# A change to a kernel

A Trainium2 kernel in raw Bass. Each change is traced through the code before it is run; then its result is given, and at the end why.

## The inputs

From the reference program:

~~~python
kernel_name = 'mk_adj_ffn_d4_adj_r2_f04b1a'
~~~

The reference program's inputs, by name, type and shape:

~~~text
x: float32 [16, 512, 128]
adj: int32 [16, 512, 512]
L0_gnn_Wq: float32 [128, 128]
L0_gnn_bq: float32 [128]
L0_gnn_Wk: float32 [128, 128]
L0_gnn_bk: float32 [128]
L0_gnn_Wv: float32 [128, 128]
L0_gnn_bv: float32 [128]
L0_gnn_Wo: float32 [128, 128]
L0_gnn_bo: float32 [128]
L0_ffn_W_ih: float32 [512, 128]
L0_ffn_W_hh: float32 [512, 128]
L0_ffn_b_ih: float32 [512]
L0_ffn_b_hh: float32 [512]
L0_ffn_W_lin: float32 [2, 128]
L0_ffn_b_lin: float32 [2]
L0_ffn_fw_att: float32 [1, 128]
L0_ffn_bw_att: float32 [1, 128]
L1_gnn_Wqkv: float32 [384, 128]
L1_gnn_bqkv: float32 [384]
L1_gnn_Wo: float32 [128, 128]
L1_gnn_bo: float32 [128]
L1_gnn_ln1_g: float32 [128]
L1_gnn_ln1_b: float32 [128]
L1_gnn_W1: float32 [512, 128]
L1_gnn_b1: float32 [512]
L1_gnn_W2: float32 [128, 512]
L1_gnn_b2: float32 [128]
L1_gnn_ln2_g: float32 [128]
L1_gnn_ln2_b: float32 [128]
L1_ffn_attention_mask: float32 [8, 1, 1, 2048]
L1_ffn_wr: float32 [128, 1]
L1_ffn_br: float32 [1]
L1_ffn_w1: float32 [128, 512]
L1_ffn_b1: float32 [512]
L1_ffn_w2: float32 [512, 128]
L1_ffn_b2: float32 [128]
L2_gnn_W: float32 [128, 128]
L2_gnn_a: float32 [256]
L2_ffn_Wr: float32 [128, 8]
L2_ffn_br: float32 [8]
L2_ffn_ln_g: float32 [8, 128]
L2_ffn_ln_b: float32 [8, 128]
L2_ffn_W1: float32 [8, 128, 512]
L2_ffn_b1: float32 [8, 512]
L2_ffn_W2: float32 [8, 512, 128]
L2_ffn_b2: float32 [8, 128]
L3_gnn_W: float32 [128, 128]
L3_gnn_a: float32 [1, 256]
L3_ffn_ln1_w: float32 [128]
L3_ffn_ln2_w: float32 [128]
L3_ffn_wq: float32 [128, 128]
L3_ffn_wk: float32 [64, 128]
L3_ffn_wv: float32 [64, 128]
L3_ffn_wo: float32 [128, 128]
L3_ffn_router_w: float32 [8, 128]
L3_ffn_w1: float32 [8, 341, 128]
L3_ffn_w2: float32 [8, 128, 341]
L3_ffn_w3: float32 [8, 341, 128]
~~~

## The kernel

This version passes the check below. Parts that the changes do not touch are left out, as marked.

~~~python
from contextlib import ExitStack
import numpy as np
import concourse.bass as bass
from concourse import mybir
F32 = mybir.dt.float32
BF16 = mybir.dt.bfloat16
I32 = mybir.dt.int32
ALU = mybir.AluOpType
ACT = mybir.ActivationFunctionType
AX = mybir.AxisListType
P = 128
B = 16
N = 512
D = 128
T = N // P
BIG = 1e30
E_ = 8
# ... lines 18 to 40 left out
        for n, after in zip(numbers, numbers[1:] + [None]):
# ... lines 42 to 46 left out
    def __init__(self, engine, sem, base=0):
        self.engine, self.sem, self.base, self.n = engine, sem, base, 0
# ... lines 49 to 219 left out
def mha_stage(core, k, tag, heads, head_dim, groups, scale, out_res, sym=False, rope=False, from_xn=False, route=None):
    nc = core.nc
    with ExitStack() as ctx:
# ... lines 223 to 257 left out
        route_ps = m.ps("route")
        count_ps = route_ps[:, T * E_:]
# ... lines 260 to 264 left out
        S = {n: m.sem(n) for n in names + Router.NAMES}
        router = Router(m, core, route, S, False)
        if rope:
            at = {"rows": 0, "early": (2, 3, 4, 5), "values": 3, "back": 7, "ctx": 10, "out": 12, "v": 13}
        else:
            at = {"values": 3, "back": 5, "ctx": 8, "out": 10, "v": 11, "late": (12, 13), "rows": 20, "early": (22, 24),
# ... lines 271 to 289 left out
        def _(pool):
# ... lines 291 to 301 left out
            def graph(b, s, first=False, last=False):
                if rope:
# ... lines 304 to 308 left out
                    if b >= 6:
                        router.landed(pool, (b - 6) // 2, b % 2)
# ... lines 311 to 333 left out
            router.constants(pool)
            normalise(0)
            for b in range(B + 5):
# ... lines 337 to 340 left out
                if b >= 5:
                    half = (b - 5) % 2 * T
                    router.scatter(pool, (b - 5) // 2, range(half, half + T))
                if b % 2 and 0 <= (b - 3) // 2 < B // 2:
                    pool.wait_ge(S["tail"], (b - 1) * (2 * T + 3))
                    router.scales(pool, (b - 3) // 2)
        @block.tensor
        def _(pe):
# ... lines 349 to 409 left out
            def values(b, k, s):
                t = ORDER[k]
                own = slice(t * P, (t + 1) * P)
                done = b * (items // 2) + 2 * (k + 1) + 1
                if k == 0:
                    pe.wait_ge(S["v_ready"], b + 1 + 1)
                    pe.wait_ge(S["oT_ready"], b + 1)
                pe.wait_ge(S["probT_act"], done)
                pe.wait_ge(S["probT_dve"], done)
                for u in range(keys(t)):
                    for j in range(4):
                        last = pe.matmul(o_ps[0][32 * j:32 * j + 32, own], v32[s][:, u, j, :], probT[:, j, u, own],
                                         start=(u == 0), stop=(u == t))
                last.then_inc(S["pv_done"], 1)
# ... lines 424 to 441 left out
            def graph(b, s, first=False, last=False):
                for n in range(items):
                    scores(b, s, n)
                    if n == at["values"] and not first:
                        values(b - 1, T - 1, 1 - s)
                    if n > 4 and n % 4 == at["values"]:
                        values(b, n // 4 - 1, s)
# ... lines 449 to 452 left out
                    if not first:
                        if n == at["back"]:
# ... lines 455 to 473 left out
            def route_turn(x):
                if x:
                    pe.wait_ge(S["r_taken"], x)
                if x >= 2 and x % 2 == 0:
                    pe.wait_ge(S["r_marked"], x // 2)
                router.turn(pe, x, route_ps)
            def route_count(g):
                pe.wait_ge(S["r_taken"], 2 * (g + 1))
                router.count_picked(pe, g, count_ps)
            def routing(p, n):
                if p % 2 and 0 <= (p - 3) // 2 < B // 2:
                    if n in (4, 10):
                        route_turn(p - 3 + n // 10)
                    if n in (7, 13):
                        router.rate(pe, p - 3 + n // 10, route_ps)
# ... lines 489 to 499 left out
            values(B - 1, T - 1, (B - 1) % 2)
# ... lines 501 to 507 left out
        def _(act):
# ... lines 509 to 542 left out
            def routing(p, n):
                if p % 2 and 0 <= (p - 3) // 2 < B // 2:
                    if n in (2, 6):
                        router.normal(act, p - 3 + n // 6)
                    if n in (5, 11):
                        router.take_turned(act, p - 3 + n // 11, route_ps)
                    if n == 15:
                        router.exponents(act, (p - 3) // 2)
            def graph(b, s, first=False, last=False):
                for n in range(items):
# ... lines 553 to 562 left out
                    if not first:
                        if n == at["values"] + 1:
# ... lines 565 to 570 left out
                    if n == at["values"] + 4 * T + 1:
# ... lines 572 to 591 left out
        def _(dve):
# ... lines 593 to 694 left out
            def routing(p, n):
                if p % 2 and 0 <= (p - 3) // 2 < B // 2:
                    if n in (8, 14):
                        router.take(dve, p - 3 + n // 14, route_ps)
                    if n == 14:
                        router.lower_logits(dve, (p - 3) // 2)
                elif p % 2 == 0 and 0 <= (p - 4) // 2 < B // 2:
                    g = (p - 4) // 2
                    if n == 0:
                        router.weigh(dve, g)
                    elif n == 1:
                        router.compare(dve)
                    elif n == 2:
                        router.order_picks(dve)
                    elif n == 3:
                        router.set_gates(dve)
                    elif n == 6:
                        router.find_places(dve, g, count_ps)
                    elif n == 7:
                        router.fill_rows(dve, g)
            def graph(b, s, first=False, last=False):
                dve.wait_ge(S["adj_free"], 1 if rope else b + 1)
                for n in range(items):
# ... lines 718 to 730 left out
                    if not first:
                        if n == at["back"] + 1:
# ... lines 733 to 749 left out
            router.begin(dve)
# ... lines 751 to 769 left out
            router.table(dve)
def attn_stage(core, k, tag, out_res, sym=False):
# ... lines 772 to 780 left out
    with ExitStack() as ctx:
# ... lines 782 to 817 left out
        S = {n: m.sem(n) for n in names}
# ... lines 819 to 824 left out
        def need(engine, sem, count):
            if not isinstance(count, int) or count > 0:
                engine.wait_ge(S[sem], count)
                if not isinstance(count, int) and engine.engine in (nc.gpsimd.engine, nc.sync.engine):
                    apart(engine, core)
# ... lines 830 to 989 left out
        def _(pe):
# ... lines 991 to 1056 left out
            def values(b, s, quad):
                g, u = quad // 4, quad % 4
                if u == 0:
                    need(pe, "v_ready", b + 1)
                    need(pe, "oT_ready", 2 * b + g)
                need(pe, "prob_ready", ITEMS * b + 4 * quad + 4)
                for j in range(4):
                    last = pe.matmul(o_ps[32 * j:32 * j + 32, :], v32[s][:, u, 4 * g + j, :], prob[:, (4 * quad + j) % RING, :],
                                     start=(u == 0), stop=(u == T - 1))
                last.then_inc(S["pv_done"], 1)
# ... lines 1067 to 1083 left out
            def period(b, s, has_t, has_s, prep, tail):
                for n in range(ITEMS):
# ... lines 1086 to 1089 left out
                    if n % 4 == 2:
                        if n == 2 and tail:
                            values(b - 1, 1 - s, 7)
                        if n >= 6 and has_t:
                            values(b, s, n // 4 - 1)
# ... lines 1095 to 1268 left out
def lstm_stage(core, k):
# ... lines 1270 to 1283 left out
    with ExitStack() as ctx:
# ... lines 1285 to 1297 left out
        exponent, limit = m.sb("exponent", [P, 1], I32), m.sb("limit", [P, 1], I32)
# ... lines 1299 to 1311 left out
        forward, both = m.sb("forward", [P, 1]), m.sb("both", [P, 1])
# ... lines 1313 to 1325 left out
        S = {n: m.sem(n) for n in names}
# ... lines 1327 to 1488 left out
        def _(dve):
# ... lines 1490 to 1540 left out
            setup.step(dve.tensor_tensor(exponent[:, :], widest[:, :].bitcast(I32), limit[:, :], ALU.bitwise_and))
            setup.settle()
            setup.step(dve.tensor_scalar(power[:, :], exponent[:, :], -1.0, 255 * BIT, ALU.mult, ALU.add))
# ... lines 1544 to 1663 left out
def ffn1_stage(core, k):
    nc = core.nc
    H = 4
    with ExitStack() as ctx:
# ... lines 1668 to 1684 left out
        S = {n: m.sem(n) for n in names}
# ... lines 1686 to 1772 left out
        def _(dve):
# ... lines 1774 to 1777 left out
            def take(b, s):
                chain = Chain(dve, S["take_chain"], b * T)
                dve.wait_ge(S["out_done"], b + 1)
                o = out_ps[s][:, :].rearrange("p (t d) -> p t d", t=T)
                dve.wait_ge(S["biased"], b + 1)
                dve.tensor_tensor(r[s][:, :, :], o, y_biased[s][:, :, :], ALU.add).then_inc(S["out_taken"], 1)
                dve.wait_ge(S["out_taken"], b + 1 + 2)
                for t in range(T):
                    chain.step(dve.bn_stats(six[:, t, :], r[s][:, t, :]))
                chain.settle()
                for t in range(T):
                    ins = dve.bn_aggr(rstat[s][:, t, :], six[:, t, :])
                ins.then_inc(S["r_ready"], 1)
# ... lines 1791 to 1803 left out
            def graph(b, s, first=False, last=False):
                take(b, s)
# ... lines 1806 to 1811 left out
    def __init__(self, m, core, S, source, shifted=True):
        self.core, self.S, self.source, self.shifted = core, S, source, shifted
# ... lines 1814 to 1827 left out
        S, xn = self.S, self.xn[b % 3][:, :, :]
# ... lines 1829 to 1836 left out
def pairs(engine, graph, first=0, last=B):
# ... lines 1838 to 1853 left out
        S = {n: m.sem(n) for n in names}
# ... lines 1855 to 1858 left out
        earlier, later = m.sb("earlier", [P, T, N], BF16), m.sb("later", [P, T, N], BF16)
# ... lines 1860 to 2013 left out
class Router:
    NAMES = ["r_zero", "r_const", "r_scale", "r_scaled", "r_rows", "r_turned", "r_xT", "r_rated", "r_taken", "r_low", "r_exp", "r_picked",
             "r_counted", "r_chain", "r_marked", "r_table"]
    CONSTANTS = 10
    R = 2 * T
    def __init__(self, m, core, k, S, renorm, each=2):
        self.core, self.k, self.S, self.renorm, self.each = core, k, S, renorm, each
# ... lines 2021 to 2024 left out
        self.scale, self.inner, self.back, self.shift = (m.sb(f"r_{n}", [P, B, T]) for n in ("scale", "inner", "back", "shift"))
# ... lines 2026 to 2044 left out
        if renorm:
            self.mine, self.taken = m.sb("r_mine", [P, TILES, E_]), m.sb("r_taken", [P, TILES, E_])
# ... lines 2047 to 2049 left out
        S = self.S
# ... lines 2051 to 2068 left out
    def scales(self, pool, g):
        S = self.S
# ... lines 2071 to 2080 left out
        scale, inner, back, shift = (t[:, these, :] for t in (self.scale, self.inner, self.back, self.shift))
        if self.renorm:
# ... lines 2083 to 2096 left out
            chain.step(pool.tensor_tensor(back, arg, inner, ALU.mult))
# ... lines 2098 to 2110 left out
    def scatter(self, pool, g, rows):
        s = g % RING
        pool.wait_ge(self.S["r_marked"], g + 1)
# ... lines 2114 to 2121 left out
    def normal(self, act, b):
        S = self.S
        g, i = b // 2, b % 2
        s = g % RING
        act.wait_ge(S["r_scaled"], b // self.each + 1)
        if g >= RING:
            act.wait_ge(self.sent[s], 16 * 2 * self.R * (g // RING))
        for t in range(T):
            how = {"bias": self.shift[:, b, t:t + 1]} if self.renorm else {}
            ins = act.activation(self.rows[s][:, i * T + t, 0:D], self.source[:, b, t, :], ACT.Identity,
                                 scale=self.scale[:, b, t:t + 1], **how)
        ins.then_inc(S["r_rows"], 1)
    def take_turned(self, act, b, bank):
        act.wait_ge(self.S["r_turned"], b + 1)
        if b:
            act.wait_ge(self.S["r_rated"], b)
        else:
            act.wait_ge(self.core.params_in[self.k], 16)
        if self.renorm:
            ins = act.copy(self.xT[:, :], bank[:, :])
        else:
            ins = act.activation(self.xT[:, :], bank[:, :], ACT.Identity, scale=self.param("ln2w"))
        ins.then_inc(self.S["r_xT"], 1)
# ... lines 2145 to 2151 left out
    def rate(self, pe, b, rate_ps):
        S = self.S
        pe.wait_ge(S["r_xT"], b + 1)
        if b:
            pe.wait_ge(S["r_taken"], b)
# ... lines 2157 to 2161 left out
    def count_picked(self, pe, g, count_ps):
        S = self.S
        R = self.R
        if g:
            pe.wait_ge(S["r_marked"], g)
        else:
            pe.wait_ge(S["r_const"], self.CONSTANTS)
        pe.wait_ge(S["r_picked"], g + 1)
        line = self.picked[:, :, :].rearrange("p e r -> p (e r)")
        pe.matmul(count_ps[:, 0:E_ * R], self.lower[:, :], line, start=True, stop=True)
        pe.matmul(count_ps[:, E_ * R:2 * E_ * R], self.ones[:, :], line, start=True, stop=True).then_inc(S["r_counted"], 1)
# ... lines 2173 to 2179 left out
    def take(self, dve, b, rate_ps):
        S = self.S
        i = b % 2
        dve.wait_ge(S["r_rated"], b + 1)
        self.chain.settle()
        out = self.logits[:, i * T:(i + 1) * T, :]
        got = rate_ps[:, 0:T * E_].rearrange("p (t e) -> p t e", t=T)
        if not self.renorm:
            dve.tensor_copy(out, got).then_inc(S["r_taken"], 1)
            return
        dve.tensor_tensor(out, got, self.back[:, b, :].unsqueeze(2).broadcast_to([P, T, E_]), ALU.mult).then_inc(S["r_taken"], 1)
        dve.wait_ge(S["r_taken"], b + 1)
        self.chain.step(dve.tensor_tensor(out, out, self.param("ebr").unsqueeze(1).broadcast_to([P, T, E_]), ALU.add))
    def lower_logits(self, dve, g):
        chain = self.chain
        chain.settle()
        dve.wait_ge(self.S["r_taken"], 2 * (g + 1))
# ... lines 2197 to 2199 left out
    def pick(self, dve, g):
        self.weigh(dve, g)
        self.compare(dve)
        self.order_picks(dve)
        self.set_gates(dve)
    def weigh(self, dve, g):
        S = self.S
# ... lines 2207 to 2225 left out
    def order_picks(self, dve):
        chain, R = self.chain, self.R
        chain.settle()
        chain.step(dve.tensor_tensor(self.above[:, :, :, :], self.above[:, :, :, :], self.ties[:, :, :, :], ALU.max))
        chain.settle()
        chain.step(dve.tensor_reduce(self.rank[:, :, :], self.above[:, :, :, :], AX.X, ALU.add))
        chain.settle()
        dve.tensor_scalar(self.picked[:, :, :].rearrange("p e r -> p r e"), self.rank[:, :, :], float(TOP), None, ALU.is_lt)\
            .then_inc(self.S["r_picked"], 1)
        chain.step(dve.scalar_tensor_tensor(self.prob[:, :, :], self.rank[:, :, :], float(TOP), self.prob[:, :, :], ALU.is_lt, ALU.mult))
        chain.step(dve.tensor_tensor(self.region[:, :, :], self.count[:, :].unsqueeze(2).broadcast_to([P, E_, R]),
                                     self.first[:, :].unsqueeze(2).broadcast_to([P, E_, R]), ALU.add))
    def set_gates(self, dve):
        chain = self.chain
        chain.settle()
        chain.step(dve.tensor_reduce(self.kept[:, :], self.prob[:, :, :], AX.X, ALU.add))
        chain.settle()
        if not self.renorm:
            chain.step(dve.tensor_scalar(self.kept[:, :], self.kept[:, :], 1e-9, None, ALU.add))
            chain.settle()
        chain.step(dve.reciprocal(self.inv2[:, :], self.kept[:, :]))
        chain.settle()
        chain.step(dve.tensor_tensor(self.gate[:, :, :], self.prob[:, :, :], self.wide(self.inv2[:, :]), ALU.mult))
    def mark_rows(self, dve, g, count_ps):
        self.find_places(dve, g, count_ps)
        self.fill_rows(dve, g)
    def find_places(self, dve, g, count_ps):
        S = self.S
        chain, R = self.chain, self.R
        line = lambda x: x[:, :, :].rearrange("p e r -> p (e r)")
        before, every = count_ps[:, 0:E_ * R], count_ps[:, E_ * R:2 * E_ * R]
# ... lines 2257 to 2272 left out
    def fill_rows(self, dve, g):
        S = self.S
# ... lines 2275 to 2279 left out
        chain.step(dve.tensor_copy(self.core.slot[:, 1, cut], self.most[:, :]))
        chain.step(dve.tensor_tensor(self.core.slot[:, 0, cut], self.sum[:, :], self.most[:, :], ALU.subtract))
        chain.step(dve.tensor_copy(out[:, :, D], self.mark[:, cut]))
        chain.step(dve.tensor_copy(out[:, :, D + 1], self.most[:, :]))
        chain.settle()
        chain.step(dve.tensor_tensor(shared[:, :, :], shared[:, :, :], gate[:, :, :], ALU.mult))
        chain.settle()
        chain.step(dve.tensor_reduce(self.high[:, :], shared[:, :, :], AX.X, ALU.add))
        chain.step(dve.tensor_tensor(place[:, :, :], gate[:, :, :], shared[:, :, :], ALU.subtract))
        chain.settle()
        chain.step(dve.tensor_reduce(out[:, :, D + 2], place[:, :, :], AX.X, ALU.add))
        chain.settle()
        chain.step(dve.tensor_tensor(out[:, :, D + 3], self.high[:, :], out[:, :, D + 2], ALU.subtract))
        chain.settle()
        dve.sem_inc(S["r_marked"], 1)
    def table(self, dve):
        core = self.core
        t_ = Chain(dve, self.S["r_table"])
        count, full, ends, begun, spent, whose, left = self.count, self.full, self.ends, self.begun, self.spent, self.whose, self.left
        over, steps, number = self.over, self.steps, self.number
        t_.step(dve.tensor_tensor(over[:, :, :], count[:, :].unsqueeze(2).broadcast_to([P, E_, OWN // WIDE]),
                                  steps[:, :].unsqueeze(1).broadcast_to([P, E_, OWN // WIDE]), ALU.is_gt))
        t_.settle()
        t_.step(dve.tensor_reduce(full[:, :], over[:, :, :], AX.X, ALU.add))
        t_.settle()
        t_.step(dve.tensor_tensor_scan(ends[:, :], self.ones[:, 0:E_], full[:, :], 0.0, ALU.mult, ALU.add))
        t_.settle()
        t_.step(dve.tensor_tensor(begun[:, :, :], number[:, :].unsqueeze(2).broadcast_to([P, TILES, E_]),
                                  ends[:, :].unsqueeze(1).broadcast_to([P, TILES, E_]), ALU.is_ge))
        t_.settle()
        t_.step(dve.tensor_reduce(whose[:, :], begun[:, :, :], AX.X, ALU.add))
        t_.step(dve.tensor_tensor(spent[:, :, :], begun[:, :, :], full[:, :].unsqueeze(1).broadcast_to([P, TILES, E_]), ALU.mult))
        t_.settle()
        t_.step(dve.tensor_reduce(left[:, :], spent[:, :, :], AX.X, ALU.add))
        t_.step(dve.tensor_scalar(core.tile_first[:, :], whose[:, :], float(OWN), None, ALU.mult))
        t_.step(dve.tensor_scalar(core.tile_expert[:, :], whose[:, :], float(E_ - 1), None, ALU.min))
        t_.settle()
        t_.step(dve.tensor_tensor(left[:, :], number[:, :], left[:, :], ALU.subtract))
        t_.settle()
        t_.step(dve.scalar_tensor_tensor(core.tile_first[:, :], left[:, :], float(WIDE), core.tile_first[:, :], ALU.mult, ALU.add))
        t_.settle()
        t_.step(dve.tensor_scalar(core.tile_row[:, :], core.tile_first[:, :], float(E_ * OWN), None, ALU.min))
        if not self.renorm:
            t_.settle()
            return
        t_.step(dve.tensor_tensor(self.mine[:, :, :], whose[:, :].unsqueeze(2).broadcast_to([P, TILES, E_]),
                                  self.order_e[:, :].unsqueeze(1).broadcast_to([P, TILES, E_]), ALU.is_equal))
        t_.settle()
        for c in range(6):
            if c < 4:
                values = self.param("eb1").rearrange("p (e n) -> p n e", n=4)[:, c, :]
            else:
                values = self.param("eg" if c == 4 else "ebt")
            t_.step(dve.tensor_tensor(self.taken[:, :, :], self.mine[:, :, :], values.unsqueeze(1).broadcast_to([P, TILES, E_]), ALU.mult))
            t_.settle()
            t_.step(dve.tensor_reduce(core.tile_const[:, c, :], self.taken[:, :, :], AX.X, ALU.add))
            t_.settle()
def gat_stage(core, k, i, route=None, renorm=False):
    nc = core.nc
    SLOPE = 0.2
    with ExitStack() as ctx:
        m = Mem(nc, ctx, f"gat{i}")
        names = ["stat_done", "half_mean", "xn_ready", "adj_in0", "adj_in1", "mask_ready", "wide_set", "wa_done", "wa_ready",
                 "xt_done", "xT_ready", "t_done", "s_done", "s_ready", "h_done", "h_ready", "masked", "max_chain", "max_ready", "leaky", "s_low", "low_ready",
                 "prob_ready", "turned", "copied", "v_done", "rinv_ready", "upd_done", "stat_chain", "const_set", "stat_out", "power_set", "again_chain"]
        S = {n: m.sem(n) for n in names + Router.NAMES}
        rstd, shift = m.sb("rstd", [P, B, T]), m.sb("shift", [P, B, T])
        scratch, term = m.sb("scratch", [P, B, T]), m.sb("term", [P, B, T])
        xn = [m.sb(f"xn{s}", [P, T, D]) for s in range(2)]
        adj_raw = [m.sb(f"adj_raw{s}", [P, T, N], I32) for s in range(2)]
        mask = [m.sb(f"mask{s}", [P, T, N], BF16) for s in range(2)]
        xT = m.sb("xT", [P, N])
        a_wide, wa = m.sb("a_wide", [P, P]), m.sb("wa", [P, P + 1])
        h = [m.sb(f"h{s}", [P, T, D]) for s in range(2)]
        s_col, s_low, nmax, total = ([m.sb(f"{n}{s}", [P, T]) for s in range(2)] for n in ("s_col", "s_low", "nmax", "total"))
        tmax, low, rinv = (m.sb(n, [P, T]) for n in ("tmax", "low", "rinv"))
        z = [m.sb(f"z{s}", [P, T, N]) for s in range(2)]
        probT = m.sb("probT", [P, T, T, P])
        six = m.sb("six", [P, T, 6])
        row_ps, s_ps, o_ps, t_ps = (m.ps(n) for n in ("row_ps", "s_ps", "o_ps", "t_ps"))
# ... lines 2360 to 2365 stand in the diff
            scale, down, power = m.sb("scale", [P, T]), m.sb("down", [P, T]), m.sb("power", [P, T])
            arg, square = m.sb("arg", [P, T]), m.sb("square", [P, T])
        par = lambda name: core.param(k, name)
        w, wt, a = par(f"gw{i}"), par(f"gwt{i}"), par(f"ga{i}")
        block = ctx.enter_context(nc.Block())
        def need(engine, sem, count):
            if count > 0:
                engine.wait_ge(S[sem], count)
        @block.sync
        def _(sp):
            core.load_params(sp, k + 1)
            adj = core.dram["adj"].rearrange("b (t p) n -> b p t n", p=P)
            for b in range(B):
                need(sp, "mask_ready", b - 1)
                sp.dma_start(adj_raw[b % 2][:, :, :], adj[b]).then_inc(S[f"adj_in{b % 2}"], 16)
        @block.gpsimd
        def _(pool):
            def normalise(b):
                s = b % 2
                need(pool, "xt_done", b - 1)
                pool.tensor_tensor(xn[s][:, :, :], core.x_res[:, b], over_features(rstd[:, b]), ALU.mult).then_inc(S["half_mean"], 1)
                need(pool, "half_mean", b + 1)
                pool.tensor_tensor(xn[s][:, :, :], xn[s][:, :, :], over_features(shift[:, b]), ALU.add).then_inc(S["xn_ready"], 1)
            def renormalise(b):
                chain = Chain(pool, S["again_chain"], 9 * b)
                mean, var = core.x_stat[:, b, :, 0], core.x_stat[:, b, :, 1]
                need(pool, "stat_out", b + 1)
                need(pool, "again_chain", 9 * b)
                chain.step(pool.tensor_scalar(arg[:, :], var, LN_EPS, None, ALU.add))
                chain.step(pool.tensor_scalar(down[:, :], mean, -1.0, None, ALU.mult))
                chain.settle()
                chain.step(pool.tensor_tensor(scale[:, :], arg[:, :], power[:, :], ALU.pow))
                chain.settle()
                pool.tensor_tensor(core.mid[:, b], core.x_res[:, b], over_features(scale[:, :]), ALU.mult).then_inc(S["again_chain"], 1)
                chain.n += 1
                chain.step(pool.tensor_tensor(down[:, :], down[:, :], scale[:, :], ALU.mult))
                chain.step(pool.tensor_tensor(square[:, :], scale[:, :], scale[:, :], ALU.mult))
                chain.settle()
                pool.tensor_tensor(core.mid[:, b], core.mid[:, b], over_features(down[:, :]), ALU.add)
                chain.step(pool.tensor_tensor(square[:, :], square[:, :], var, ALU.mult))
                chain.settle()
                chain.step(pool.tensor_scalar(arg[:, :], square[:, :], 1e-6, None, ALU.add))
                chain.settle()
                chain.step(pool.tensor_tensor(core.rms[:, b], arg[:, :], power[:, :], ALU.pow))
                assert chain.n == 9, chain.n
            if renorm:
                pool.memset(power[:, :], -0.5).then_inc(S["power_set"], 1)
                need(pool, "power_set", 1)
            need(pool, "stat_done", STATS[False])
            normalise(0)
            normalise(1)
            if route:
                router.constants(pool)
            for b in range(LAST + 1):
                if b + 2 < B:
                    normalise(b + 2)
                if renorm and b:
                    renormalise(b - 1)
                if route and 0 <= b - 1 < B:
                    need(pool, "stat_out", b)
                    router.scales(pool, b - 1)
                if route and b >= 5:
                    half = (b + 1) % 2 * T
                    router.scatter(pool, (b - 5) // 2, range(half, half + T))
            if renorm:
                renormalise(B - 1)
        @block.tensor
        def _(pe):
            pe.wait_ge(core.params_in[k], 16)
            need(pe, "wide_set", 1)
            pe.matmul(s_ps[:, 0:P], wt, a_wide[:, :], start=True, stop=True).then_inc(S["wa_done"], 1)
            pe.matmul(t_ps[:, 0:1], wt, a[:, 0:1], start=True, stop=True).then_inc(S["wa_done"], 1)
            def rows_in(b):
                need(pe, "xn_ready", b + 1)
                need(pe, "h_ready", b)
                if route:
                    need(pe, "r_xT", b - 3)
                turn(pe, core, row_ps, xn[b % 2]).then_inc(S["xt_done"], 1)
# ... lines 2444 to 2455 stand in the diff
                for t in range(T):
                    last = pe.matmul(row_ps[:, t * D:(t + 1) * D], xT[:, t * P:(t + 1) * P], w, start=True, stop=True)
                last.then_inc(S["h_done"], 1)
            def back(b, t):
                need(pe, "prob_ready", T * b + t + 1)
                need(pe, "copied", T * b + t - 1)
                for u in range(T):
                    ins = pe.transpose(tpose[t % 2][:, u * P:(u + 1) * P], z[b % 2][:, t, u * P:(u + 1) * P], core.ident[:, :])
                ins.then_inc(S["turned"], 1)
            def values(b, t):
                if t == 0:
                    need(pe, "h_ready", b + 1)
                    need(pe, "upd_done", b)
                need(pe, "copied", T * b + t + 1)
                for u in range(T):
                    last = pe.matmul(o_ps[:, t * D:(t + 1) * D], probT[:, t, u, :], h[b % 2][:, u, :], start=(u == 0), stop=(u == T - 1))
                if t == T - 1:
                    last.then_inc(S["v_done"], 1)
            def route_turn(x):
                need(pe, "h_ready", min(x + 4, B))
# ... lines 2476 to 2485 stand in the diff
                project(b)
            for b in range(LAST + 1):
                if route and 0 <= b - 3 < B:
                    route_rate(b - 3)
# ... lines 2490 to 2505 stand in the diff
                    values(b, T - 1)
                if b + 2 < B:
                    project(b + 2)
        @block.scalar
        def _(act):
            need(act, "wa_done", 2)
            act.copy(wa[:, 0:P], s_ps[:, 0:P]).then_inc(S["wa_ready"], 1)
            act.copy(wa[:, P:P + 1], t_ps[:, 0:1]).then_inc(S["wa_ready"], 1)
            def rows_in(b):
                need(act, "xt_done", b + 1)
                need(act, "h_done", b)
                act.copy(xT[:, :], row_ps[:, :]).then_inc(S["xT_ready"], 1)
            def project(b):
                need(act, "s_done", b + 1)
                need(act, "max_ready", b - 1)
                act.mul(s_low[b % 2][:, :], s_ps[:, 0:T], SLOPE).then_inc(S["s_low"], 1)
                need(act, "leaky", T * (b - 1))
                act.copy(s_col[b % 2][:, :], s_ps[:, 0:T]).then_inc(S["s_ready"], 1)
                need(act, "h_done", b + 1)
                need(act, "v_done", b - 1)
                act.copy(flat(h[b % 2][:, :, :]), row_ps[:, :]).then_inc(S["h_ready"], 1)
            def lower(b, t):
                if t == 0:
                    need(act, "s_low", b + 1)
                need(act, "masked", T * b + t + 1)
                need(act, "leaky", T * b + t - 1)
                act.activation(zlow[t % 2][:, :], z[b % 2][:, t, :], ACT.Identity, bias=s_low[b % 2][:, t:t + 1], scale=SLOPE)\
                    .then_inc(S["low_ready"], 1)
            def exponent(b, t):
                need(act, "leaky", T * b + t + 1)
                if t == 0:
                    need(act, "max_ready", b + 1)
                act.activation(z[b % 2][:, t, :], z[b % 2][:, t, :], ACT.Exp, bias=nmax[b % 2][:, t:t + 1],
                               accum_out=total[b % 2][:, t:t + 1]).then_inc(S["prob_ready"], 1)
            def take(b, t):
                need(act, "turned", T * b + t + 1)
                if t == 0:
                    need(act, "v_done", b)
                act.copy(probT[:, t, :, :].rearrange("p u q -> p (u q)"), tpose[t % 2][:, :]).then_inc(S["copied"], 1)
            rows_in(0)
            project(0)
# ... lines 2547 to 2558 stand in the diff
                if ahead:
                    lower(b + 1, 0)
                if inside:
                    exponent(b, 3)
# ... lines 2563 to 2586 stand in the diff
            dve.wait_ge(core.params_in[k], 16)
            dve.tensor_copy(a_wide[:, :], a[:, 1:2].broadcast_to([P, P])).then_inc(S["wide_set"], 1)
            if route:
                router.begin(dve)
            def forbid(b):
                s = b % 2
                need(dve, f"adj_in{s}", 16 * (b // 2 + 1))
                need(dve, "masked", T * (b - 1))
                dve.tensor_scalar(mask[s][:, :, :], adj_raw[s][:, :, :], 0.0, -BIG, ALU.is_le if i == 2 else ALU.is_equal,
                                  ALU.mult).then_inc(S["mask_ready"], 1)
            def masked(b):
                need(dve, "t_done", b + 1)
                need(dve, "mask_ready", b + 1)
                need(dve, "turned", T * (b - 1))
                for t in range(T):
                    dve.tensor_tensor_reduce(z[b % 2][:, t, :], t_ps[:, :], mask[b % 2][:, t, :], 1.0, -3e38, ALU.add, ALU.max,
                                             tmax[:, t:t + 1]).then_inc(S["masked"], 1)
            def maximum(b):
                chain = Chain(dve, S["max_chain"], b)
                need(dve, "s_ready", b + 1)
                need(dve, "prob_ready", T * (b - 1))
                need(dve, "masked", T * (b + 1))
                chain.step(dve.scalar_tensor_tensor(low[:, :], tmax[:, :], -1.0, s_col[b % 2][:, :], ALU.mult, ALU.subtract))
                chain.settle()
                dve.scalar_tensor_tensor(nmax[b % 2][:, :], low[:, :], SLOPE, low[:, :], ALU.mult, ALU.min).then_inc(S["max_ready"], 1)
            def leak(b, t):
                need(dve, "low_ready", T * b + t + 1)
                if t == 0:
                    need(dve, "s_ready", b + 1)
                dve.scalar_tensor_tensor(z[b % 2][:, t, :], z[b % 2][:, t, :], s_col[b % 2][:, t:t + 1], zlow[t % 2][:, :],
                                         ALU.add, ALU.max).then_inc(S["leaky"], 1)
            def out(b):
                need(dve, "prob_ready", T * (b + 1))
                dve.reciprocal(rinv[:, :], total[b % 2][:, :]).then_inc(S["rinv_ready"], 1)
                need(dve, "rinv_ready", b + 1)
                need(dve, "v_done", b + 1)
                for t in range(T):
                    ins = dve.scalar_tensor_tensor(core.x_res[:, b, t, :], o_ps[:, t * D:(t + 1) * D], rinv[:, t:t + 1],
                                                   core.x_res[:, b, t, :], ALU.mult, ALU.add)
                ins.then_inc(S["upd_done"], 1)
                chain = Chain(dve, S["stat_chain"], T * b)
                need(dve, "upd_done", b + 1)
                for t in range(T):
                    chain.step(dve.bn_stats(six[:, t, :], core.x_res[:, b, t, :]))
                chain.settle()
                for t in range(T):
                    ins = dve.bn_aggr(core.x_stat[:, b, t, :], six[:, t, :])
                ins.then_inc(S["stat_out"], 1)
            forbid(0)
            forbid(1)
            masked(0)
            leak(0, 0)
            maximum(0)
            for t in range(1, T):
                leak(0, t)
            for b in range(LAST + 1):
                if b + 1 < B:
                    masked(b + 1)
                    maximum(b + 1)
                picks = route and 4 <= b < B + 4 and b % 2 == 0
                if route and 0 <= b - 3 < B:
# ... lines 2648 to 2660 stand in the diff
                    leak(b + 1, 3)
                if picks:
                    router.compare(dve)
                if b + 2 < B:
# ... lines 2665 to 2673 stand in the diff
    nc = core.nc
    NUMBER = int(swiglu)
    if swiglu:
        FULL = 341
        WID = [P, P, FULL - 2 * P]
    else:
        FULL = 512
        WID = [P] * 4
    HT = len(WID)
    G = WIDE // P
    ROUNDS = TILES // QUEUE
    with ExitStack() as ctx:
        m = Mem(nc, ctx, f"expert{k}")
        names = ["xt_done", "xT_ready", "hid_done", "hid_read", "silu_ready", "out_done", "y_ready", "dump_set", "biased", "unused",
                 "target_set", "gate_set", "base_ready"]
        S = {n: m.sem(n) for n in names}
        sent, y_sent = core.sent[NUMBER], core.y_sent[NUMBER]
        w_in, x_in, b2_in = ([m.sem(f"{n}{q}") for q in range(QUEUE)] for n in ("w_in", "x_in", "b2_in"))
        at2 = FULL * (2 if swiglu else 1)
        w_buf = [m.sb(f"w{q}", [P, at2 + HT * D]) for q in range(QUEUE)]
        x_buf = [m.sb(f"x{q}", [P, G, ROW]) for q in range(QUEUE)]
        y_buf = [m.sb(f"y{q}", [P, G, D]) for q in range(QUEUE)]
        dump, target = m.sb("dump", [P, TILES, G]), [m.sb(f"target{q}", [P, G], I32) for q in range(QUEUE)]
        idle = [m.sb(f"idle{q}", [P, G]) for q in range(QUEUE)]
        index = m.sb("index", [P, TILES, G])
        upper = [m.sb(f"upper{q}", [P, G]) for q in range(QUEUE)]
        gate = [m.sb(f"gate{q}", [P, G]) for q in range(QUEUE)]
        xT = [m.sb(f"xT{s}", [P, WIDE]) for s in range(2)]
        hid = [m.sb(f"hid{s}", [P, HT, WIDE]) for s in range(2)]
        tp = [m.ps(f"tp{s}") for s in range(2)]
        hid_ps = [m.ps(f"hid_ps{i}") for i in range(4)]
        out_ps = [m.ps(f"out_ps{s}") for s in range(2)]
        if swiglu:
            silu = [m.sb(f"silu{i}", [P, WIDE]) for i in range(2)]
        else:
            b2_buf = [m.sb(f"b2{q}", [P, D]) for q in range(QUEUE)]
        PARTS = 3 if swiglu else 2
        par = lambda name: core.param(k, name)
        block = ctx.enter_context(nc.Block())
        @block.sync
        def _(sp):
            core.load_params(sp, k + 1)
            w = core.dram["weights"]
            first, second = (PLACE[n][0] for n in (("hw1", "hw2") if swiglu else ("ew1", "ew2")))
            def load(n, j, q, again=True):
                if again:
                    sp.wait_ge(S["y_ready"], n - QUEUE + 1)
                e = sp.value_load(core.tile_expert[0:1, bass.ds(n, 1)], min_val=0, max_val=E_ - 1)
                at = sp.value_load(core.tile_row[0:1, bass.ds(n, 1)], min_val=0, max_val=E_ * OWN)
                sp.dma_start(x_buf[q][:, :, :], core.rows[NUMBER][bass.ds(at, WIDE), :].rearrange("(p t) d -> p t d", t=G))\
                    .then_inc(x_in[q], 16)
                sp.dma_start(w_buf[q][:, 0:FULL], w[:, bass.ds(e * FULL + first, FULL)]).then_inc(w_in[q], 16)
                if swiglu:
                    sp.dma_start(w_buf[q][:, FULL:2 * FULL], w[:, bass.ds(e * FULL + PLACE["hw3"][0], FULL)]).then_inc(w_in[q], 16)
                else:
                    b2 = PLACE["eb2"][0]
                    sp.dma_start(b2_buf[q][:, :], w[bass.ds(e, 1), b2:b2 + D].broadcast_to([P, D])).then_inc(b2_in[q], 16)
                sp.dma_start(w_buf[q][:, at2:at2 + HT * D], w[:, bass.ds(e * (HT * D) + second, HT * D)]).then_inc(w_in[q], 16)
            for s in range(RING):
                sp.wait_ge(sent[s], 16 * 4 * T * len(range(s, B // 2, RING)))
            for q in range(QUEUE):
                load(q, 0, q, again=False)
            with sp.Fori(1, ROUNDS) as j:
                for q in range(QUEUE):
                    load(j * QUEUE + q, j, q)
        @block.gpsimd
        def _(pool):
            pool.iota(dump[:, :, :], pattern=[[WIDE, TILES], [1, G]], base=1 + 2 * B * N, channel_multiplier=G,
                      allow_small_or_imprecise_dtypes=True).then_inc(S["dump_set"], 1)
            pool.iota(index[:, :, :], pattern=[[0, TILES], [1, G]], base=0, channel_multiplier=G,
                      allow_small_or_imprecise_dtypes=True).then_inc(S["dump_set"], 1)
            for n in range(TILES):
                q = n % QUEUE
                pool.wait_ge(S["target_set"], n + 1)
                pool.wait_ge(S["y_ready"], n + 1)
                for t in range(G):
                    pool.indirect_dma_start(out=core.y_rows[NUMBER][:, :],
                                            out_offset=bass.IndirectOffsetOnAxis(ap=target[q][:, t:t + 1], axis=0),
                                            in_=y_buf[q][:, t, :], in_offset=None).then_inc(y_sent[q], 16)
        @block.tensor
# ... lines 2754 to 2903 left out
def combine_stage(core, k, swiglu, store=False):
# ... lines 2905 to 2909 left out
        S = {n: m.sem(n) for n in ["added", "base_ready", "out_ready", "stat_chain", "saved"]}
# ... lines 2911 to 2975 left out
def program(core):
# ... lines 2977 to 2982 left out
    gat_stage(core, 5, 2, route=6)
    expert_stage(core, 6, False)
    combine_stage(core, 6, False)
    gat_stage(core, 7, 3, renorm=True)
    mha_stage(core, 8, "mha3", 4, 32, 1, 32 ** -0.5, core.mid, rope=True, route=9)
    expert_stage(core, 9, True)
    combine_stage(core, 9, True, store=True)
# ... lines 2990 to 3041 left out
    both = lambda v: np.repeat(v.T.reshape(P, 2, 32), 2, axis=1).reshape(P, P)
# ... lines 3043 to 3067 left out
~~~

## The check

Each version is built for the chip and then run in the instruction-level simulator with its race detector on. The run must end, and the outputs must be finite and agree with the reference within bounds. A version can fail by a data race, a semaphore race, a deadlock, NaN or inf, wrong values, a read of memory that it has not written, or a refusal by the build. The simulator fills memory that was never written with NaN and refuses most reads of bytes that still belong to an earlier tile.

## Change 1, to the kernel above

~~~diff
--- before.py
+++ after.py
@@ -2360,6 +2360,7 @@
         tpose = [m.ps(f"tpose{n}") for n in range(2)]
         zlow = [m.ps(f"zlow{n}") for n in range(2)]
         rate_ps = [s_ps[:, (2 + n) * T * E_:(3 + n) * T * E_] for n in range(2)]
+        count_ps = s_ps[:, 2 * P:3 * P]
         router = Router(m, core, route, S, True, each=1) if route else None
         LAST = B + 4 if route else B - 1
         if renorm:
@@ -2444,12 +2445,11 @@
             def project(b):
                 need(pe, "xT_ready", b + 1)
                 need(pe, "masked", T * b)
-                if route:
-                    need(pe, "r_marked", (b - 5) // 2)
                 pe.matmul(t_ps[:, :], wa[:, 0:P], xT[:, :], start=True, stop=True).then_inc(S["t_done"], 1)
                 need(pe, "s_ready", b)
                 if route:
                     need(pe, "r_taken", b - 4)
+                    need(pe, "r_marked", (b - 5) // 2)
                 for t in range(T):
                     last = pe.matmul(s_ps[:, t:t + 1], xT[:, t * P:(t + 1) * P], wa[:, P:P + 1], start=True, stop=True)
                 last.then_inc(S["s_done"], 1)
@@ -2476,10 +2476,11 @@
                 router.turn(pe, x, row_ps)
             def route_rate(x):
                 need(pe, "s_ready", min(x + 5, B))
+                need(pe, "r_marked", (x - 1) // 2)
                 router.rate(pe, x, rate_ps[x % 2])
             def route_count(g):
-                need(pe, "masked", T * min(2 * g + 7, B))
-                router.count_picked(pe, g, t_ps)
+                need(pe, "r_taken", min(2 * g + 3, B))
+                router.count_picked(pe, g, count_ps)
             need(pe, "wa_ready", 2)
             for b in range(2):
                 rows_in(b)
@@ -2490,16 +2491,17 @@
                 if b < B:
                     back(b, 0)
                     back(b, 1)
+                if b < B:
+                    values(b, 0)
+                    back(b, 2)
+                    values(b, 1)
                 if route and 5 <= b and b % 2:
                     route_count((b - 5) // 2)
-                if b < B:
-                    values(b, 0)
                 if route and 0 <= b - 2 < B:
                     route_turn(b - 2)
-                for t in range(2, T):
-                    if b < B:
-                        back(b, t)
-                        values(b, t - 1)
+                if b < B:
+                    back(b, 3)
+                    values(b, 2)
                 if b + 2 < B:
                     rows_in(b + 2)
                 if b < B:
@@ -2547,12 +2549,12 @@
             for t in range(T):
                 lower(0, t)
             exponent(0, 0)
+            exponent(0, 1)
             rows_in(1)
             project(1)
             for b in range(LAST + 1):
                 inside, ahead = b < B, b + 1 < B
                 if inside:
-                    exponent(b, 1)
                     take(b, 0)
                     exponent(b, 2)
                     take(b, 1)
@@ -2563,24 +2565,25 @@
                 if ahead:
                     lower(b + 1, 1)
                 if route and 0 <= b - 2 < B:
-                    router.take_turned(act, b - 2, row_ps)
+                    router.normal(act, b - 2)
                 if inside:
                     take(b, 2)
                 if ahead:
                     lower(b + 1, 2)
                 if route and 4 <= b < B + 4 and b % 2 == 0:
                     router.exponents(act, b // 2 - 2)
+                if route and 0 <= b - 2 < B:
+                    router.take_turned(act, b - 2, row_ps)
+                if inside:
+                    take(b, 3)
                 if b + 2 < B:
                     rows_in(b + 2)
-                if inside:
-                    take(b, 3)
                 if ahead:
                     lower(b + 1, 3)
                     exponent(b + 1, 0)
+                    exponent(b + 1, 1)
                 if b + 2 < B:
                     project(b + 2)
-                if route and 0 <= b - 1 < B:
-                    router.normal(act, b - 1)
         @block.vector
         def _(dve):
             rsqrt_stats(dve, S["stat_done"], rstd[:, :, :], shift[:, :, :], core.x_stat, scratch[:, :, :], term[:, :, :], LN_EPS)
@@ -2648,13 +2651,18 @@
                     router.take(dve, b - 3, rate_ps[(b - 3) % 2])
                     if b % 2 == 0:
                         router.lower_logits(dve, b // 2 - 2)
+                marks = route and 5 <= b and b % 2
+                if marks:
+                    router.order_picks(dve)
                 if b + 1 < B:
                     leak(b + 1, 0)
                     leak(b + 1, 1)
-                if route and 5 <= b and b % 2:
-                    router.mark_rows(dve, (b - 5) // 2, t_ps)
+                if marks:
+                    router.set_gates(dve)
                 if b + 1 < B:
                     leak(b + 1, 2)
+                if marks:
+                    router.mark_rows(dve, (b - 5) // 2, count_ps)
                 if picks:
                     router.weigh(dve, b // 2 - 2)
                 if b + 1 < B:
@@ -2665,9 +2673,6 @@
                     forbid(b + 2)
                 if b < B:
                     out(b)
-                if picks:
-                    router.order_picks(dve)
-                    router.set_gates(dve)
             if route:
                 router.table(dve)
 def expert_stage(core, k, swiglu):
~~~

### Trace

1. Hunks in order.
- Setup: `count_ps = s_ps[:, 2 * P:3 * P]`, columns 256:384 of the s_ps bank. No new tile.
- PE `project`: the `r_marked` wait moves from before the t_ps matmul to before the s_ps matmuls.
- PE `route_rate`, `route_count`: rate gains a wait on `r_marked` of (x-1)//2. Count waits on `r_taken` instead of `masked`, and writes s_ps instead of t_ps.
- PE loop: values(b,0), back(b,2) and values(b,1) now precede the count. back(b,3) and values(b,2) follow the route turn.
- ACT prologue: exponent(0,1) moves before rows_in(1).
- ACT loop: exponent(b+1,1) comes at the end of trip b. `normal(b-2)` takes the place of `take_turned`, which moves after the exponents. take(b,3) precedes rows_in(b+2).
- DVE: order_picks and set_gates move from the end of even trip b-1 into odd trip b. mark_rows follows leak(b+1,2) and reads count_ps.

2. Columns and legality. R = 2*T = 8 and E_*R = 64, so both count matmuls fill 0:128 of the slice, which is 256:384 of 512 fp32. Logits use 64:128 of the bank and s uses 0:4. There is no overlap. The banks stay row, s, o, t, two tpose and two zlow: eight. The operands keep their engines (PE write, DVE read). Slicing a slice is already done with rate_ps.

3. Does the count's start flag harm another group in s_ps? The Trainium skill's PSUM page says a first matmul clears bits over the whole bank, not data, and that harm comes only to a group still accumulating. The s matmuls are single start/stop matmuls. PE finishes each group in program order before the next. The lines inside `rate` are left out, but they run wholly before the count.

4. Bank conflict, since the PSUM page makes two engines in one bank and quadrant an error even at disjoint columns. Take b=5, g=0.
- PE runs route_rate(2), waiting `s_ready` of 7. ACT has then read s for batches 0 to 6, which is every s issued so far (project(6) ran on trip 4).
- The count waits `r_taken` of 3, so DVE takes 0, 1 and 2 are complete. No reader remains when the count writes.
- DVE reads count_ps in find_places(0), after `r_counted` in the left-out lines.
- The next PE write to s_ps is project(7), waiting `r_marked` of (7-5)//2 = 1. That mark comes after the reads, because fill_rows settles its chain before `dve.sem_inc`.
- ACT's next read of s_ps needs s_done of project(7), so it also follows the mark.

Middle trip, b=11, g=3: rate(8) waits s_ready 13 and r_marked 3; the count waits r_taken 9; project(13) waits r_marked 4. The pattern holds.

5. The tail has no project to hold the bank. For b=15, g=5, project(17) does not exist. The next access is rate(13) on trip 16, waiting (13-1)//2 = 6 marks, and g=5 gives the sixth. For b=17, g=6, rate(14) waited s_ready 16 and the count waits r_taken 15; rate(15) on trip 18 waits 7 marks. For b=19, g=7, the count waits r_taken 16, and count_picked itself waits r_marked 7. Every tail access has its wait.

6. Does t_ps lose a guard? The count no longer goes there. Its only loop users are project's matmul and DVE `masked`. project(b) waits `masked` of T*b, covering all four reads of batch b-1. That suffices.

7. DVE program order. For group g the old order was weigh, compare (trip 2g+4), order_picks, set_gates (same trip), mark_rows (2g+5). The new one keeps that sequence with the middle pair on trip 2g+5. Picks run over even b from 4 to 18 and marks over odd b from 5 to 19, so both give g = 0 to 7.
Can something overwrite prob or above in the gap? take(2g+2) writes half of logits, after weigh(g). exponents(g+1) needs lower_logits(g+1) on trip 2g+6, after the mark. `picked` is rewritten by order_picks(g+1), after mark_rows(g) has consumed the count. Each step starts with a settle in the moved pair, `order_picks` and `set_gates`.

8. Is a settle lost between set_gates and mark_rows, since take's settle used to fall there? The first lines of find_places are left out. The mha stage calls set_gates at n == 3 and find_places at n == 6 in an even period, whose takes belong to odd periods, so the method did not lean on take. The gate operand is first seen in fill_rows, beyond settled steps, and region is settled by set_gates itself.

9. Deadlock, odd trip b=5.
- DVE: masked(6), maximum(6), take(2), order_picks, leak(6,0), leak(6,1), set_gates, leak(6,2), mark_rows(0).
- take(2) needs rate(2), which needs take_turned(2) on ACT trip 4. Met.
- PE: back(5,0..2) and values(5,0..1) need exponents up to (5,2) and takes (5,0), (5,1), which ACT reaches first. The count then needs only take(2) and order_picks on DVE, both before any leak.
- leak(6,2) needs lower(6,2), behind normal(3) and take(5,2) on ACT. take(5,2) needs back(5,2), now ahead of the count. normal(3) needs scales(3) on pool trip 4, fed by out(3).
- take_turned(3) needs route_turn(3), after the count; r_rows 4 comes from normal(3), earlier on ACT.
- PE back(5,3) needs exponent(5,3) and take(5,1), and values(5,2) needs take(5,2), all before take_turned. rows_in(7) needs take_turned(3). take(5,3) needs back(5,3), which precedes rows_in on PE.
- exponent(6,1) needs leak(6,1), ahead of mark_rows. project(7) needs the mark, which needs only lower(6,2) and the count.

No cycle closes.

10. Even trip b=6: exponents(1) on ACT needs lower_logits(1) on DVE, after take(3), after rate(3). rate(3) waits r_marked 1 from trip 5. weigh(1) then waits for exponents(1), which no longer sits behind take_turned. Fine.

11. `normal` against `sent`. RING is left out. normal is now later than before (trip x+2 instead of the end of x+1). With one slot the old order would already have stopped, since normal(2) at trip 3 would need marks of trip 5. With two slots, normal(2g+2) on trip 2g+4 needs group g-1, marked on trip 2g+3 and scattered on pool trips 2g+3 and 2g+4. Those pool trips need only stat_out up to 2g+4, given on DVE trip 2g+3.

12. Counters and prologue. prob_ready still rises in the order (b,0), (b,1), (b,2), (b,3), and copied likewise. exponent(0,1) needs leak(0,1), which follows maximum(0) and lower(0,1), none needing project(1). Writing total[(b+1)%2] early is held by `max_ready` at t=0, since maximum(b+1) follows out(b-1) and its waited-for reciprocal. normal covers x = 0 to 15 on trips 2 to 17.

13. Weighing. No fault was found. The riskiest new access is the DVE read of count_ps in the bank ACT and PE use for s. It is closed before by `need(pe, "r_taken", min(2 * g + 3, B))` behind rate's `s_ready`, and after by `need(pe, "r_marked", (b - 5) // 2)` and `(x - 1) // 2`. What remains is in left-out router lines. The forecast is a pass.

Verdict before the run: it passes the check (chance of passing: 89 in 100).

### Result

The version passed the check. It also gave the right result on a Trainium2 chip.

## Why change 1 passed

A near version failed with a data race:

~~~text
PsumBankConflict: PSUM bank conflict (core 0): PE WRITE(gat2_s_ps) and the earlier DVE READ(gat2_s_ps) both use PSUM bank 1, partitions 0-31, and nothing orders them: the earlier instruction is DVE instruction #7334 and engine PE is only synchronized with DVE instructions through #7325.
Prior Instruction I-24202 : DVE TensorTensor out=[dt.float32@gat2_r_region_set:[[64, 128], [1, 64]]] in=[dt.float32@gat2_r_region_set:[[64, 128], [1, 64]], dt.float32@gat2_s_ps_set+256:[[512, 128], [1, 64]]] op=AluOpType.add  update:S[gat2_r_chain]++1
[cut]
~~~

From that version to this one:

~~~diff
--- before.py
+++ after.py
@@ -2450,4 +2450,5 @@
                 if route:
                     need(pe, "r_taken", b - 4)
+                    need(pe, "r_marked", (b - 5) // 2)
                 for t in range(T):
                     last = pe.matmul(s_ps[:, t:t + 1], xT[:, t * P:(t + 1) * P], wa[:, P:P + 1], start=True, stop=True)
@@ -2476,6 +2477,8 @@
             def route_rate(x):
                 need(pe, "s_ready", min(x + 5, B))
+                need(pe, "r_marked", (x - 1) // 2)
                 router.rate(pe, x, rate_ps[x % 2])
             def route_count(g):
+                need(pe, "r_taken", min(2 * g + 3, B))
                 router.count_picked(pe, g, count_ps)
             need(pe, "wa_ready", 2)
~~~

Count results now share the s_ps bank (columns 256:384) with the s columns and the logits, and DVE reads them late, in `mark_rows`. The easiest break is PE's next write to that bank while DVE still reads. On trip 5, project(7) waits `need(pe, "r_marked", (b - 5) // 2)`, which is 1, and the mark for group 0 is `dve.sem_inc(S["r_marked"], 1)` after the chain settles. In the tail, with no project left, `need(pe, "r_marked", (x - 1) // 2)` holds rate(13) at 6 and rate(15) at 7. Before the count, `need(pe, "r_taken", min(2 * g + 3, B))` ends DVE's logit reads.

The near version lacked all three waits. Its message names a DVE add into `gat2_r_region_set` reading `gat2_s_ps_set+256`, the count slice, followed by an unordered PE write to that bank. The message as printed does not say which PE write; likely project's s matmul or a rate. The two `r_marked` waits order both. The `r_taken` wait guards the mirror case, count against `take`, but `count_picked` already waits `r_picked` of g+1, which `order_picks` gives only after DVE has waited `r_taken` of 2g+3 in `take(2g+2)` (for g = 7, of 16 in `take(15)`), so its absence is not the fault in the message; it was not run alone.

The rule comes from the message and the PSUM page: two engines in one bank and quadrant collide even at disjoint columns. Before the change, counts sat in t_ps, and project's `r_marked` wait stood ahead of its t_ps matmul.

The trace in hindsight. The forecast was right. Steps 4 and 5 decided it; their counts hold on recounting (7, 3, 1; 13, 3, 9, 4; 6, 15, 7, 16).

Step 11 is false in "Those pool trips need only stat_out up to 2g+4": while b + 2 < B, normalise(b + 2) also waits `need(pool, "xt_done", b - 1)`, which is 2g+5 on trip 2g+4. rows_in(2g+4) supplies it on trip 2g+2, so no cycle follows.

Steps resting on left-out lines, among others: 3 (`rate`), 4 and 8 (start of `find_places`), 7 ("Each step starts with a settle" is printed for `order_picks` and `set_gates`, not for `weigh` or `compare`), 9 and 10 (waits in `fill_rows` and `exponents`), 11 (RING). The pass settles these doubts for the simulator, and this version also gave the right result on the chip.

To carry over. When a matmul result moves into a PSUM bank that other groups use, list every later PE write to that bank, tail trips included, and check that each waits for the last DVE read of the result, and that the new matmul waits for earlier readers, whatever the columns.
